# A change to a kernel

A Trainium2 kernel in raw Bass. Each change is traced through the code before it is run; then its result is given, and at the end why.

## The inputs

From the reference program:

~~~python
kernel_name = 'mk_decoder_preln_d1_seqx_r8_14d6cb'
~~~

The reference program's inputs, by name, type and shape:

~~~text
x: float32 [8, 128, 256]
ctx_2048: float32 [8, 128, 256]
L0_attn_W_dq: float32 [256, 128]
L0_attn_W_uq: float32 [128, 224]
L0_attn_W_qr: float32 [128, 32]
L0_attn_W_dkv: float32 [256, 170]
L0_attn_W_ukv: float32 [170, 480]
L0_attn_W_kr: float32 [256, 32]
L0_attn_W_o: float32 [256, 256]
L0_attn_q_ln_w: float32 [128]
L0_attn_q_ln_b: float32 [128]
L0_attn_kv_ln_w: float32 [170]
L0_attn_kv_ln_b: float32 [170]
L0_xattn_Wh: float32 [2, 128, 128]
L0_xattn_wg_w: float32 [256, 256]
L0_xattn_wo_w: float32 [256, 256]
L0_xattn_gn_gamma: float32 [256]
L0_xattn_gn_beta: float32 [256]
L0_ffn_gate_w: float32 [16, 256]
L0_ffn_w_gate_up: float32 [16, 256, 352]
L0_ffn_w_down: float32 [16, 176, 256]
L0_ffn_shared_gate_up: float32 [256, 704]
L0_ffn_shared_down: float32 [352, 256]
~~~

## The kernel

This version passes the check below. Parts that the changes do not touch are left out, as marked.

~~~python
import numpy as np
import concourse.bass as bass
from concourse import mybir
from contextlib import ExitStack
T = 128
B = 8
D = 256
KD = D // 128
H, DH = 16, 16
HN = 14
NOPE = HN * DH
ROPE = (H - HN) * DH
QP = D // 2
KP = 2 * D // 3
KPH = KP // 2
MW = QP + KP + 2 * ROPE
QW = D + ROPE
CH = 4
NC = H // CH
HD = 128
XH = D // HD
E = 16
I = 176
IH = I // 2
SI = 2 * I
SC = 3
MID = 14
SLOTS = 2 * B * T
BLOCKS = (SLOTS + E * (T - 1)) // T
LN_EPS, GN_EPS = 1e-5, 1e-3
MASKED = -1e30
VB = 8 * 2 * DH + DH
DUMMY = SLOTS
RB = 4
PAIRS = B // 2
C_ID, C_ROPE, C_HEAD, C_DECAY = 0, 128, 128 + 4 * DH, 128 + 4 * DH + 8
C_IOTA = C_DECAY + XH * T
C_N = C_IOTA + E
R_THR, R_LOW, R_BLK, R_SLOT, R_TOK, R_DUMMY = (int(v) for v in np.cumsum([0, B, E * E, BLOCKS, T, 2 * B]))
R_RING = R_DUMMY + BLOCKS
R_N = R_RING + RB
def constants():
    c = np.zeros((128, C_N), np.float32)
    p = np.arange(128)
    c[:, C_ID:C_ID + 128] = np.eye(128)
    freqs = (1.0 / 10000.0 ** (np.arange(0, DH, 2, dtype=np.float32) / DH)).astype(np.float32)
    ang = p.astype(np.float32)[:, None] * freqs[None, :]
    cos, sin = np.cos(ang), np.sin(ang)
    c[:, C_ROPE:C_ROPE + 4 * DH] = np.concatenate([cos, cos, cos, cos, -sin, sin, -sin, sin], 1)
    c[:, C_HEAD:C_HEAD + 2] = DH ** -0.5 * (p[:, None] // DH % 2 == np.arange(2)[None, :])
    for h in range(XH):
        expo = (p[None, :] - p[:, None]).astype(np.float64)
        decay = np.where(expo <= 0, (1.0 - 2.0 ** (-5.0 - h)) ** expo, 0.0)
        decay = decay / np.sqrt(decay.sum(-1))[None, :] / np.sqrt(float(HD))
        c[:, C_DECAY + h * T:C_DECAY + (h + 1) * T] = decay.T
    c[:, C_IOTA:C_IOTA + E] = np.arange(E)
    return c
def routing_constants():
    c = np.zeros((128, R_N), np.float32)
    p = np.arange(128)[:, None]
    c[:, R_THR:R_THR + B] = 128.0 * np.arange(B)
    c[:, R_LOW:R_LOW + E * E] = (np.arange(E)[None, :] < np.arange(E)[:, None]).reshape(1, -1)
    c[:, R_BLK:R_BLK + BLOCKS] = np.arange(BLOCKS)
    c[:, R_SLOT:R_SLOT + T] = np.arange(T)
    c[:, R_TOK:R_TOK + B] = T * np.arange(B)
    c[:, R_TOK + B:R_TOK + 2 * B] = p + 1
    c[:, R_RING:R_RING + RB] = RB - 1 - np.arange(RB)
    c[:, R_DUMMY:R_DUMMY + BLOCKS] = DUMMY + T * np.arange(BLOCKS) + p + 1
    return c
def bf16_constants():
    p = np.arange(128)
    c = np.concatenate([np.where(p[None, :] <= p[:, None], 0.0, MASKED), p[:, None] < p[None, :], np.eye(128)], 1)
    return c.astype(mybir.dt.np(mybir.dt.bfloat16))
def decoder_layer(nc, x, x_t, ctx_in, table, table_b, table_r, w_m, w_q, w_kv, w_out, ln_q, ln_kv, wh, wh_t, wg, wo, gn,
                  gate, w_gu, w_dn, s_gu_d, s_dn_d, out):
    f32, bf16, i32 = mybir.dt.float32, mybir.dt.bfloat16, mybir.dt.int32
    ALU, ACT, AX = mybir.AluOpType, mybir.ActivationFunctionType, mybir.AxisListType
    ctx = ExitStack()
    with ctx:
        def sb(name, shape, dt=f32):
            return ctx.enter_context(nc.sbuf_tensor(name, shape, dt))
        def sem(name):
            return ctx.enter_context(nc.semaphore(name))
        ffn_in = nc.dram_tensor("ffn_in", [B * T, D], f32).ap()
        expert_out = nc.dram_tensor("expert_out", [DUMMY + BLOCKS * T, D], f32).ap()
        tab = sb("tab", [128, C_N])
        wm_s = sb("wm_s", [128, KD, MW])
        idf = tab[:, C_ID:C_ID + 128]
        tabr = wm_s[:].rearrange("p k n -> p (k n)")[:, 0:R_N]
        tabb = sb("tabb", [128, 3 * 128], bf16)
        maskb, trib, idb = (tabb[:, i * 128:(i + 1) * 128] for i in range(3))
        onesb = sb("onesb", [128, 128], bf16)
        halfpow = sb("halfpow", [128, 3])
        wq_s = sb("wq_s", [128, QW])
        wkv_s = sb("wkv_s", [KPH, 2, NOPE + D])
        wout_s = sb("wout_s", [128, KD, D])
        lnq_s = sb("lnq_s", [128, 2])
        lnkv_s = sb("lnkv_s", [KPH, 2, 2])
        wh_s = sb("wh_s", [128, XH, HD])
        wg_s = sb("wg_s", [128, KD, D])
        wo_s = sb("wo_s", [128, KD, D])
        gn_s = sb("gn_s", [128, KD, 2])
        gate_s = sb("gate_s", [128, KD, E])
        gu_s = sb("gu_s", [128, KD, E, 2 * I])
        dn_s = sb("dn_s", [IH, 2, E, D])
        sgu_s = sb("sgu_s", [128, KD, 2 * SI])
        x_s = sb("x_s", [128, B, D])
        x1_s = sb("x1_s", [128, B, D])
        qx_s = sb("qx_s", [128, B, 4, T])
        ck_s = sb("ck_s", [128, XH, B, T])
        cv_s = sb("cv_s", [128, B, XH, HD])
        kbd = sb("kbd", [128, 2, 2, 2, T])
        mean_w = sb("mean_w", [128, 128])
        xh = sb("xh", [128, 2, D])
        xT = sb("xT", [128, 2, KD, T])
        lat = sb("lat", [128, 2, QP + KP])
        cqT = sb("cqT", [128, 2, T])
        ckvT = sb("ckvT", [KPH, 2, 2, T])
        qk = sb("qk", [128, 2, 2 * D])
        rope_t = sb("rope_t", [128, 2, 2 * ROPE])
        v_s = sb("v_s", [128, 3, 2, VB])
        qkT = sb("qkT", [128, 2, 4, T])
        mx = sb("mx", [128, 4, CH])
        pr_s = sb("pr_s", [128, 2, CH, T])
        prT = sb("prT", [128, 2, CH, T])
        rden = sb("rden", [128, 2, H])
        den = sb("den", [128, 2, H])
        oT = sb("oT", [128, 2, KD, T])
        xb = sb("xb", [128, 2, D])
        bxT = sb("bxT", [128, 2, KD, T])
        cT = qx_s[:].rearrange("p b k t -> p (b k t)")[:, 0:B * D].rearrange("p (h b t) -> p h b t", h=XH, b=B)
        wht_s, whm_s = bxT[:, 0], bxT[:, 1]
        xTr = gu_s[:, 1, E // 2:, :].rearrange("p e n -> p (e n)")[:, 0:KD * B * T].rearrange(
            "p (k b t) -> p k b t", k=KD, b=B)
        rdx = bxT[:, 1].rearrange("p k t -> p (k t)")
        rdT = bxT[:, 0].rearrange("p k t -> p (k t)")
        st = sb("st", [128, 2, 6])
        ag = sb("ag", [128, 2, 2, 2])
        ve = sb("ve", [128, 2, 2, 1])
        rs = sb("rs", [128, 2, 2, 1])
        agp = sb("agp", [128, 2, 2, 2, 2])
        vep = sb("vep", [128, 2, 2, 2])
        rsp = sb("rsp", [128, 2, 2, 2])
        ag2 = sb("ag2", [128, 2, 2, 2])
        ve2 = sb("ve2", [128, 2, 3])
        rs2 = sb("rs2", [128, 2, 3])
        LX, LX1 = range(2)
        MIX, FFN = range(2)
        bank = [ctx.enter_context(nc.psum_tensor(f"bank{i}", [128, 512], f32)) for i in range(8)]
        NX = 3
        XPARTS = [(0, 1), (1, 3), (3, 8)]
        ld_x = [sem(f"ld_x{i}") for i in range(NX)]
        (ld_table, ld_table_b, ld_w_m, ld_w_q, ld_w_kv, ld_ln, ld_w_out, ld_ctx0, ld_ctx1, ld_wh, ld_wh_t,
         ld_wg_wo, ld_gate, ld_shared, ld_gate_up, ld_down) = [sem(n) for n in (
            "ld_table ld_table_b ld_w_m ld_w_q ld_w_kv ld_ln ld_w_out ld_ctx0 ld_ctx1 ld_wh ld_wh_t ld_wg_wo ld_gate "
            "ld_shared ld_gate_up ld_down").split()]
        ld_table_r, ld_identity, ld_x_t = sem("ld_table_r"), sem("ld_identity"), [sem(f"ld_x_t{i}") for i in range(2)]
        pe_w_mean, dve_centred, dve_latents = sem("pe_w_mean"), sem("dve_centred"), sem("dve_latents")
        dve_block_hot, act_block_numbers, dve_block_numbers = sem("dve_block_hot"), sem("act_block_numbers"), sem("dve_block_numbers")
        set_ones, set_pool, set_mean = sem("set_ones"), sem("set_pool"), sem("set_mean")
        (pe_latents, pe_latents_T, pe_keys_values, pe_queries, pe_qk_T, pe_scores, pe_probs_T,
         pe_weighed, pe_rden_T, pe_attn_out, pe_x1_T, pe_cross_scores) = [sem(n) for n in (
            "pe_latents pe_latents_T pe_keys_values pe_queries pe_qk_T pe_scores pe_probs_T pe_weighed "
            "pe_rden_T pe_attn_out pe_x1_T pe_cross_scores").split()]
        pe_gates, act_gates = sem("pe_gates"), sem("act_gates")
        pe_wh_square, pe_ctx_keys, pe_ctx_values = sem("pe_wh_square"), sem("pe_ctx_keys"), sem("pe_ctx_values")
        chain = sem("chain")
        (dve_x_var, dve_queries, dve_qk_T, dve_row_max, dve_x1, dve_x1_var,
         dve_x1_normed, dve_latents_var, dve_latents_normed, dve_attn_normed, dve_rden) = [sem(n) for n in (
            "dve_x_var dve_queries dve_qk_T dve_row_max dve_x1 dve_x1_var dve_x1_normed "
            "dve_latents_var dve_latents_normed dve_attn_normed dve_rden").split()]
        (act_exp, act_keys_values, act_rden_T, act_probs_T, act_x1_T,
         act_latents, act_wh_square, act_ctx_keys, act_ctx_values) = [sem(n) for n in (
            "act_exp act_keys_values act_rden_T act_probs_T act_x1_T "
            "act_latents act_wh_square act_ctx_keys act_ctx_values").split()]
        (pool_latents_rstd, pool_x1_rstd, pool_rden_spread) = [sem(n) for n in (
            "pool_latents_rstd pool_x1_rstd pool_rden_spread").split()]
        (dve_decayed, pe_mix, dve_mix_var, pool_mix_rstd, dve_mix_normed, pe_mix_T, act_mix_T,
         pool_gated, pe_cross_out, dve_x2_var, pool_x2_rstd, dve_ffn_in, pe_ffn_in_T, act_ffn_in_T,
         pe_logits) = [sem(n) for n in (
            "dve_decayed pe_mix dve_mix_var pool_mix_rstd dve_mix_normed pe_mix_T act_mix_T pool_gated "
            "pe_cross_out dve_x2_var pool_x2_rstd dve_ffn_in pe_ffn_in_T act_ffn_in_T pe_logits").split()]
        dve_x2, pe_shared_up = sem("dve_x2"), sem("pe_shared_up")
        (dve_logits, act_router_exp, dve_top2, pe_counts, dve_block_experts) = [sem(n) for n in (
            "dve_logits act_router_exp dve_top2 pe_counts dve_block_experts").split()]
        dve_slot_hot, pe_slot_table, dve_rows, dma_ffn_in = [sem(n) for n in "dve_slot_hot pe_slot_table dve_rows dma_ffn_in".split()]
        act_shared_silu, dve_shared_hidden, pe_shared_down, dve_shared_added = [sem(n) for n in (
            "act_shared_silu dve_shared_hidden pe_shared_down dve_shared_added").split()]
        dma_gathered = [sem(f"dma_gathered{i}") for i in range(RB)]
        dma_scattered = [sem(f"dma_scattered{i}") for i in range(RB)]
        (pe_block_T, dve_block_T, pe_expert_up, act_expert_silu, dve_hidden, pe_hidden_T, act_hidden_T,
         pe_expert_down, dve_expert_out) = [sem(n) for n in (
            "pe_block_T dve_block_T pe_expert_up act_expert_silu dve_hidden pe_hidden_T act_hidden_T "
            "pe_expert_down dve_expert_out").split()]
        dma_token_outputs = [sem(f"dma_token_outputs{i}") for i in range(B)]
        dve_ring = sem("dve_ring")
        dve_first_sum, dve_second_sum, dma_out = sem("dve_first_sum"), sem("dve_second_sum"), sem("dma_out")
        def carve(t, cols):
            flat, at = t
            t[1] = at + cols
            return flat[:, at:at + cols]
        prr = [pr_s[:].rearrange("p r h t -> p (r h t)"), 0]
        ptr = [prT[:].rearrange("p r h t -> p (r h t)"), 0]
        qtr = [qkT[:].rearrange("p r h t -> p (r h t)"), 0]
        qkr = [qk[:].rearrange("p r t -> p (r t)"), 0]
# ... lines 206 to 238 left out
        sg = carve(spare, SC * 2 * T).rearrange("p (c n) -> p c n", c=SC)
        shT = v_s[:].rearrange("p a b n -> p (a b n)")[:, 0:2 * SC * 2 * T].rearrange("p (r c n) -> p r c n", r=2, c=SC)
        sdn_s = sb("sdn_s", [128, 3, D])
        by = sb("by", [128, RB, D])
# ... lines 243 to 255 left out
        def xpart(b):
            return [i for i, (lo, hi) in enumerate(XPARTS) if lo <= b < hi][0]
# ... lines 258 to 277 left out
            def expert_weights(k, e):
                sp.dma_start(gu_s[:, k, e:e + 4, :],
                             w_gu[e:e + 4, k * 128:(k + 1) * 128, :].rearrange("e p n -> p e n")).then_inc(ld_gate_up, 16)
# ... lines 281 to 307 left out
        def _(pool):
            nc.gpsimd.memset(halfpow[:], -0.5).then_inc(set_pool, 1)
            nc.gpsimd.memset(v_s[:], 0.0).then_inc(set_pool, 1)
            pool.wait_ge(set_pool, 2)
            def rsqrt(kind, b, ready, done):
                pool.wait_ge(ready, b + 1)
                nc.gpsimd.tensor_tensor(rs[:, kind, b % 2, :], ve[:, kind, b % 2, :], halfpow[:, 0:1],
                                        ALU.pow).then_inc(done, 1)
            def rsqrt_latent(b):
                pool.wait_ge(dve_latents_var, b + 1)
                nc.gpsimd.tensor_tensor(rs2[:, b % 2, :], ve2[:, b % 2, :], halfpow[:], ALU.pow).then_inc(pool_latents_rstd, 1)
            def spread_rden(b):
                pool.wait_ge(dve_rden, b + 1)
                if b >= 1:
                    pool.wait_ge(pe_rden_T, b)
                nc.gpsimd.tensor_copy(rdx.rearrange("p (h d) -> p h d", h=H),
                                      rden[:, b % 2, :].unsqueeze(2).to_broadcast([128, H, DH])).then_inc(pool_rden_spread, 1)
            tiles = lambda b: 0 <= b < B
            rsqrt_latent(0)
# ... lines 327 to 336 left out
            def rsqrt_pair(kind, q, ready, done):
                pool.wait_ge(ready, q + 1)
                nc.gpsimd.tensor_tensor(rsp[:, kind, q % 2, :], vep[:, kind, q % 2, :], halfpow[:, 0:2], ALU.pow).then_inc(done, 1)
            def gate_mix(q):
                pool.wait_ge(act_gates, q + 1)
                pool.wait_ge(act_mix_T, q + 1)
                if q >= 2:
                    pool.wait_ge(pe_cross_out, q - 1)
                nc.gpsimd.tensor_tensor(zT[q % 2][:], qx_s[:, 2 * q:2 * q + 2, 0:KD, :].rearrange("p b k t -> p k b t"),
                                        yT[q % 2][:], ALU.mult).then_inc(pool_gated, 1)
# ... lines 347 to 358 left out
            LAG = RB + 3
# ... lines 360 to 373 left out
        def _(pe):
# ... lines 375 to 382 left out
                    last = mm(latent_bank(b)[:, 0:MW], xTr[:, k, b, :], wm_s[:, k, :], start=k == 0, stop=k == KD - 1)
                last.then_inc(pe_latents, 1)
            def weight_mean():
                pe.wait_ge(set_mean, 1)
                pe.wait_ge(ld_w_m, 16)
                for k in range(KD):
                    last = mm(bank[2][:, 0:MW], mean_w[:], wm_s[:, k, :], start=k == 0, stop=k == KD - 1)
                last.then_inc(pe_w_mean, 1)
            def latent_transpose(b):
                pe.wait_ge(dve_latents_normed, b + 1)
                tr(latent_bank(b)[:, 0:T], lat[:, b % 2, 0:QP], idf)
                for k in range(2):
                    last = tr(latent_bank(b)[0:KPH, (k + 1) * T:(k + 2) * T],
                              lat[:, b % 2, QP + k * KPH:QP + (k + 1) * KPH], idf)
                last.then_inc(pe_latents_T, 1)
            def keys_values(b):
                pe.wait_ge(act_latents, b + 1) if b < 2 else pe.wait_ge(dve_latents, b - 1)
                if b == 1:
                    pe.wait_ge(act_keys_values, 1)
                if b == 2:
                    pe.wait_ge(act_ctx_values, 3)
                if b >= 3:
                    pe.wait_ge(dve_x1, b - 2)
                for k in range(2):
                    last = mm(bank[3][:, 0:NOPE + D], ckvT[:, b % 2, k, :], wkv_s[:, k, :], start=k == 0, stop=k == 1)
                last.then_inc(pe_keys_values, 1)
            def queries(b):
                if b >= 4:
                    pe.wait_ge(act_x1_T, b - 3)
                mm(latent_bank(b)[:, 0:QW], cqT[:, b % 2, :], wq_s[:], start=True, stop=True).then_inc(pe_queries, 1)
            def qk_transpose(b):
                pe.wait_ge(dve_queries, b + 1)
                pe.wait_ge(act_keys_values, b + 1)
                if b == 1:
                    pe.wait_ge(act_ctx_keys, 4)
                if b == 2:
                    pe.wait_ge(act_ctx_values, 4)
                for k in range(4):
                    last = tr(qk_bank(b)[:, k * T:(k + 1) * T], qk[:, b % 2, k * 128:(k + 1) * 128], idf)
                last.then_inc(pe_qk_T, 1)
            def mask(b, r):
                if b:
                    pe.wait_ge(act_exp, NC * (b - 1) + r + 1)
                mm(score_bank(r)[:].rearrange("p (h k) -> p h k", h=CH), idb, maskb.unsqueeze(1).to_broadcast([128, CH, T]),
                   start=True, stop=False, skip_group_check=True)
            def scores(b):
                pe.wait_ge(dve_qk_T, b + 1)
                for g in range(2):
                    for r in range(NC):
                        rows = slice(32 * r, 32 * r + 32)
                        last = mm(score_bank(r)[:, g * 2 * T:(g + 1) * 2 * T].rearrange("p (h k) -> p h k", h=2),
                                  qkT[rows, b % 2, g, :], kbd[rows, b % 2, g, :, :], start=False, stop=g == 1,
                                  skip_group_check=True)
                last.then_inc(pe_scores, 1)
            def prob_transpose(n):
                pe.wait_ge(act_exp, n + 1)
                if n >= 1:
                    pe.wait_ge(act_probs_T, n)
                for h in range(CH):
                    last = tr(bank[2][:, h * T:(h + 1) * T], pr_s[:, n % 2, h, :], idf)
                last.then_inc(pe_probs_T, 1)
            def weigh_values(n):
                b, c = n // NC, n % NC
                pe.wait_ge(act_probs_T, n + 1)
                if c == 0:
                    pe.wait_ge(dve_attn_normed, b) if b else pe.wait_ge(act_ctx_keys, 3)
                half, par = c // 2, c % 2
                for h in range(CH):
                    v0 = (4 * half + h) * 2 * DH
                    v0 = VB - DH + v0 if par else v0
                    last = mm(bank[6][2 * DH * h:2 * DH * (h + 1), half * T:(half + 1) * T],
                              v_s[:, b % 3].rearrange("p a n -> p (a n)")[:, v0:v0 + 2 * DH], prT[:, n % 2, h, :],
                              start=c == 0, stop=c == NC - 1, skip_group_check=True)
                last.then_inc(pe_weighed, 1)
            def out_bank(b):
                return bank[3] if b < B - 1 else bank[0]
            def rden_transpose(b):
                pe.wait_ge(pool_rden_spread, b + 1)
                for k in range(KD):
                    last = mm(bank[6][:, (KD + k) * T:(KD + k + 1) * T], rdx[:, k * T:(k + 1) * T], idf,
                              start=False, stop=False, skip_group_check=True)
                last.then_inc(pe_rden_T, 1)
            def out_project(b):
                pe.wait_ge(dve_attn_normed, b + 1)
                pe.wait_ge(dve_qk_T, min(b + 3, B))
                if b == B - 2:
                    pe.wait_ge(act_x1_T, b)
                if b == B - 1:
                    pe.wait_ge(act_exp, NC * B - 2)
                for k in range(KD):
                    last = mm(out_bank(b)[:, 0:D], oT[:, b % 2, k, :], wout_s[:, k, :], start=k == 0, stop=k == KD - 1)
                last.then_inc(pe_attn_out, 1)
            def cross_transpose(b):
                pe.wait_ge(dve_x1_normed, b + 1)
                if b < B - 4:
                    pe.wait_ge(dve_latents, b + 3)
                if b == B - 4:
                    pe.wait_ge(dve_x1, b + 2)
                if b == B - 3:
                    pe.wait_ge(act_x1_T, b)
                for k in range(KD):
                    last = tr(x1T_bank(b)[:, k * T:(k + 1) * T], xb[:, b % 2, k * 128:(k + 1) * 128], idf)
                last.then_inc(pe_x1_T, 1)
            def cross_scores(b):
                pe.wait_ge(act_x1_T, b + 1)
                if b == 0:
                    pe.wait_ge(act_exp, NC * B - 3)
                for h in range(XH):
                    last = mm(bank[7][:, h * T:(h + 1) * T], ck_s[:, h, b, :], qx_s[:, b, XH + h, :],
                              start=b == 0 and h == 0, stop=b == B - 1, skip_group_check=True)
                last.then_inc(pe_cross_scores, 1)
            def wh_square():
                pe.wait_ge(ld_wh_t, 16)
                for h in range(XH):
                    last = mm(bank[7][:, h * HD:(h + 1) * HD], wht_s[:, h, :], wht_s[:, h, :], start=True, stop=True)
                last.then_inc(pe_wh_square, 1)
            def ctx_keys(g, h):
                pe.wait_ge((ld_ctx0, ld_ctx1)[g], 16)
                pe.wait_ge(act_wh_square, 1)
                if g:
                    pe.wait_ge(act_keys_values, 2) if h else pe.wait_ge(dve_queries, 2)
                mm(ctx_key_bank(g, h)[:].rearrange("p (j t) -> p j t", j=4), whm_s[:, h, :], cT[:, h, 4 * g:4 * g + 4, :],
                   start=True, stop=True).then_inc(pe_ctx_keys, 1)
            def ctx_values(g, j):
                if g == 0:
                    pe.wait_ge(ld_wh, 16)
                    pe.wait_ge(act_ctx_keys, j + 1)
                else:
                    pe.wait_ge(act_keys_values, 3) if j else pe.wait_ge(dve_qk_T, 2)
                for u in range(2):
                    for h in range(XH):
                        last = mm(ctx_value_bank(g, j)[:, u * D + h * HD:u * D + (h + 1) * HD],
                                  cT[:, h, 4 * g + 2 * j + u, :], wh_s[:, h, :], start=True, stop=True)
                last.then_inc(pe_ctx_values, 1)
            def gates(q, m):
                if m == 0:
                    pe.wait_ge(act_x1_T, 2 * q + 2)
                    pe.wait_ge(act_gates, q) if q else pe.wait_ge(dve_queries, B)
                for k in range(KD):
                    last = mm(bank[4][:, 2 * m * T:2 * (m + 1) * T], wg_s[:, k, m * 128:(m + 1) * 128],
                              qx_s[:, 2 * q:2 * q + 2, XH + k, :], start=k == 0, stop=k == KD - 1)
                if m == KD - 1:
                    last.then_inc(pe_gates, 1)
            tiles = lambda b: 0 <= b < B
            weight_mean()
            wh_square()
            front_project(0)
            front_project(1)
            ctx_keys(0, 0)
            pe.wait_ge(ld_identity, 16)
            latent_transpose(0)
            ctx_keys(0, 1)
            pe.wait_ge(ld_w_q, 16)
            pe.wait_ge(ld_w_kv, 16)
            keys_values(0)
            queries(0)
            latent_transpose(1)
            ctx_values(0, 0)
            ctx_values(0, 1)
            qk_transpose(0)
            keys_values(1)
            queries(1)
            pe.wait_ge(ld_table_b, 16)
            mask(0, 0)
            pe.wait_ge(act_ctx_values, 2)
            mask(0, 1)
            mask(0, 2)
            pe.wait_ge(dve_qk_T, 1)
            for i in range(B):
                n = NC * i
                mask(i, 3)
                scores(i)
                if tiles(i - 1):
                    prob_transpose(n - 1)
                    weigh_values(n - 2)
                    rden_transpose(i - 1)
                if i == 0:
                    ctx_keys(1, 0)
                    ctx_keys(1, 1)
                if tiles(i + 2):
                    front_project(i + 2)
                if i == 1:
                    ctx_values(1, 1)
                if i == B - 1:
                    cross_transpose(i - 2)
                if i == B - 1:
                    gates(1, 0)
                    gates(1, 1)
                prob_transpose(n)
                if tiles(i - 1):
                    pe.wait_ge(act_rden_T, i)
                    weigh_values(n - 1)
                if tiles(i + 1):
                    qk_transpose(i + 1)
                    mask(i + 1, 0)
                    mask(i + 1, 1)
                prob_transpose(n + 1)
                weigh_values(n)
                if i == 1:
                    pe.wait_ge(ld_w_out, 16)
                if tiles(i - 1):
                    out_project(i - 1)
                if tiles(i + 2):
                    latent_transpose(i + 2)
                if i == 0:
                    ctx_values(1, 0)
                prob_transpose(n + 2)
                weigh_values(n + 1)
                if tiles(i + 1):
                    mask(i + 1, 2)
                if tiles(i - 2) and i < B - 1:
                    cross_transpose(i - 2)
                if tiles(i + 2):
                    keys_values(i + 2)
                    queries(i + 2)
                if i == B - 2:
                    pe.wait_ge(ld_wg_wo, 48)
                    gates(0, 0)
                    gates(0, 1)
                if i == B - 1:
                    gates(2, 0)
                    gates(2, 1)
            prob_transpose(NC * B - 1)
            weigh_values(NC * B - 2)
            weigh_values(NC * B - 1)
            rden_transpose(B - 1)
            cross_transpose(B - 2)
            cross_scores(0)
            cross_scores(1)
            out_project(B - 1)
            for b in range(2, B - 1):
                cross_scores(b)
            cross_transpose(B - 1)
            cross_scores(B - 1)
            gates(3, 0)
            def cross_mix(q):
                pe.wait_ge(dve_decayed, 1)
                o = bank[mix_bank[q]][:].rearrange("p (b h e) -> p b h e", b=2, h=XH)
                for h in range(XH):
                    last = mm(o[:, :, h, :], aT[:, h, :], cv_s[:, 2 * q:2 * q + 2, h, :],
                              start=h == 0, stop=h == XH - 1, skip_group_check=True)
                last.then_inc(pe_mix, 1)
            def mix_transpose(q):
                pe.wait_ge(dve_mix_normed, q + 1)
                if q:
                    pe.wait_ge(act_mix_T, q)
                for b in range(2):
                    for k in range(KD):
                        last = tr(bank[2][:, (2 * k + b) * T:(2 * k + b + 1) * T],
                                  yh[q % 2][:, b, k * 128:(k + 1) * 128], idf)
                last.then_inc(pe_mix_T, 1)
            def cross_out(q):
                pe.wait_ge(pool_gated, q + 1)
                if q >= 2:
                    pe.wait_ge(dve_x2, q - 1)
                for b in range(2):
                    for k in range(KD):
                        last = mm(bank[cross_bank[q % 2]][:, b * D:(b + 1) * D], zT[q % 2][:, k, b, :], wo_s[:, k, :],
                                  start=b == 0 and k == 0, stop=b == 1 and k == KD - 1, skip_group_check=True)
                last.then_inc(pe_cross_out, 1)
            def ffn_transpose(q):
                pe.wait_ge(dve_ffn_in, q + 1)
                if q >= 1:
                    pe.wait_ge(act_ffn_in_T, q)
                for b in range(2):
                    for k in range(KD):
                        last = tr(bank[4][:, (2 * k + b) * T:(2 * k + b + 1) * T],
                                  x1_s[:, 2 * q + b, k * 128:(k + 1) * 128], idf)
                last.then_inc(pe_ffn_in_T, 1)
            def router(q):
                pe.wait_ge(act_ffn_in_T, q + 1)
                for b in (2 * q, 2 * q + 1):
                    for k in range(KD):
                        last = mm(bank[5][:, b * E:(b + 1) * E], xfT[:, k, b, :], gate_s[:, k, :],
                                  start=k == 0, stop=k == KD - 1)
                last.then_inc(pe_logits, 1)
            def shared_up(q, c):
                n, r = SC * q + c, shared_rows(c)
                pe.wait_ge(act_ffn_in_T, q + 1)
# ... lines 662 to 681 left out
            def count_pairs():
# ... lines 683 to 685 left out
                for t in range(B - 1):
                    mm(rank[:, (t + 1) * E:].rearrange("p (t e) -> p t e", e=E), onesb[:],
                       mb[:, t:t + 1, :].to_broadcast([128, B - 1 - t, E]), start=t == 0, stop=False,
                       skip_group_check=True)
                mm(rank, trib, mb[:].rearrange("p t e -> p (t e)"), start=False, stop=True, skip_group_check=True)
                for t in range(B):
                    last = mm(bank[2][:, B * E:(B + 1) * E], onesb[:], mb[:, t, :], start=t == 0, stop=t == B - 1)
# ... lines 693 to 703 left out
            def block_transpose(slot, nth, i):
                pe.wait_ge(dma_gathered[slot], 16 * nth + 16)
                if not (isinstance(i, int) and i < 2):
                    pe.wait_ge(dve_block_T, i - 1)
                for k in range(KD):
                    last = tr(bank[6 + slot % 2][:, k * T:(k + 1) * T], bx[:, slot, k * 128:(k + 1) * 128], idf)
                last.then_inc(pe_block_T, 1)
            def hidden_transpose(i, par):
                pe.wait_ge(dve_hidden, i + 1)
                if not (isinstance(i, int) and i == 0):
                    pe.wait_ge(act_hidden_T, i)
                for k in range(2):
                    last = tr(bank[1][0:IH, k * T:(k + 1) * T], bh[:, par, k * IH:(k + 1) * IH], idf)
                last.then_inc(pe_hidden_T, 1)
            def expert_up(i, par, e):
                pe.wait_ge(dve_block_T, i + 1)
                if not (isinstance(i, int) and i < 2):
                    pe.wait_ge(dve_hidden, i - 1)
                for k in range(KD):
                    last = mm(bank[2 + par][:, 0:2 * I], bxT[:, par, k, :], gu_s[:, k, bass.ds(e, 1), :],
                              start=k == 0, stop=k == KD - 1)
                last.then_inc(pe_expert_up, 1)
            def expert_down(i, par, e):
                pe.wait_ge(act_hidden_T, i + 1)
                for k in range(2):
                    last = mm(bank[4 + par][:, 0:D], bhT[:, par, k, :], dn_s[:, k, bass.ds(e, 1), :],
                              start=k == 0, stop=k == 1)
                last.then_inc(pe_expert_down, 1)
            expert_reg = [pe.alloc_register(f"expert{j}") for j in range(RB)]
            def read_expert(i, slot):
                pe.reg_load(expert_reg[slot], bei[0:1, bass.ds(i, 1)])
            def expert(slot):
                return pe.snap(expert_reg[slot], min_val=0, max_val=E - 1)
            def step(i, j, nth):
                par = j % 2
                block_transpose((j + 3) % RB, nth + (j + 3) // RB, i + 1)
                expert_up(i, par, expert((j + 2) % RB))
                read_expert(i + 1, (j + 3) % RB)
                hidden_transpose(i - 1, 1 - par)
                expert_down(i - 2, par, expert(j % RB))
# ... lines 744 to 771 left out
            shared_down(0)
            shared_up(1, 2)
            shared_up(2, 0)
            slot_table()
            shared_up(2, 1)
            shared_up(2, 2)
            pe.wait_ge(dve_block_experts, 1)
            read_expert(0, 0)
            read_expert(1, 1)
            shared_down(1)
            read_expert(2, 2)
            pe.wait_ge(dve_shared_hidden, 2 * SC + 1)
            block_transpose(0, 0, 0)
            shared_down(2)
            block_transpose(1, 0, 1)
            pe.wait_ge(ld_gate_up, 16 * 8)
            pe.wait_ge(ld_down, 16 * 4)
            expert_up(0, 0, expert(0))
            block_transpose(2, 0, 2)
            pe.wait_ge(dve_shared_added, 2)
            expert_up(1, 1, expert(1))
            hidden_transpose(0, 0)
            FULL = (BLOCKS - 3) // RB
            for nth in range(FULL):
                for j in range(RB):
                    step(nth * RB + (j + 2), j, nth)
                    if nth * RB + (j + 2) == MID:
                        shared_up(PAIRS - 1, 0)
            for i in range(RB * FULL + 2, BLOCKS - 1):
                step(i, i - 2 - RB * FULL, FULL)
            i = BLOCKS - 1
            expert_up(i, i % 2, expert(i % RB))
            hidden_transpose(i - 1, 1 - i % 2)
            expert_down(i - 2, i % 2, expert((i - 2) % RB))
            hidden_transpose(i, i % 2)
            expert_down(i - 1, 1 - i % 2, expert((i - 1) % RB))
            pe.wait_ge(dve_expert_out, i - 1)
            expert_down(i, i % 2, expert(i % RB))
            shared_up(PAIRS - 1, 1)
            shared_up(PAIRS - 1, 2)
            shared_down(PAIRS - 1)
        @block.scalar
        def _(act):
            copy = lambda o, i: nc.scalar.activation(o, i, ACT.Copy)
            def exps(n):
                act.wait_ge(dve_row_max, n + 1)
                if n >= 2:
                    act.wait_ge(pe_probs_T, n - 1)
                if n >= 2 * NC and n % NC == 0:
                    act.wait_ge(dve_rden, n // NC - 1)
                for h in range(CH):
                    d0 = n % NC // 2 * 8 + 2 * h + n % 2
                    last = nc.scalar.activation(pr_s[:, n % 2, h, :], score_bank(n)[:, h * T:(h + 1) * T], ACT.Exp,
                                                bias=mx[:, n % 4, h:h + 1], accum_out=den[:, n // NC % 2, d0:d0 + 1])
                last.then_inc(act_exp, 1)
            def kv_out(b):
                act.wait_ge(pe_keys_values, b + 1)
                if b >= 2:
                    act.wait_ge(pe_qk_T, b - 1)
                if b >= 3:
                    act.wait_ge(pe_weighed, NC * (b - 2))
                copy(qk[:, b % 2, D:D + NOPE], bank[3][:, 0:NOPE])
                copy(v_s[:, b % 3, :, 0:VB - DH].rearrange("p a (h e) -> p a h e", h=8)[:, :, :, 0:DH],
                     bank[3][:, NOPE:NOPE + D].rearrange("p (a h d) -> p a h d", a=2, h=8)).then_inc(act_keys_values, 1)
            def rdT_out(b):
                act.wait_ge(pe_rden_T, b + 1)
                if b >= 1:
                    act.wait_ge(dve_attn_normed, b)
                copy(rdT, bank[6][:, KD * T:2 * KD * T]).then_inc(act_rden_T, 1)
            def prT_out(n):
                act.wait_ge(pe_probs_T, n + 1)
                if n >= 2:
                    act.wait_ge(pe_weighed, n - 1)
                copy(prT[:, n % 2, :, :].rearrange("p k t -> p (k t)"), bank[2][:]).then_inc(act_probs_T, 1)
            def x1T_out(b):
                act.wait_ge(pe_x1_T, b + 1)
                copy(qx_s[:, b, XH:XH + KD, :].rearrange("p k t -> p (k t)"),
                     x1T_bank(b)[:, 0:D]).then_inc(act_x1_T, 1)
            def gates_out(q):
                act.wait_ge(pe_gates, q + 1)
                nc.scalar.activation(qx_s[:, 2 * q:2 * q + 2, 0:KD, :], bank[4][:].rearrange("p (k b t) -> p b k t", k=KD, b=2),
                                     ACT.Relu).then_inc(act_gates, 1)
            def latents_out(b):
                act.wait_ge(pe_latents_T, b + 1)
                nc.scalar.activation(cqT[:, b % 2, :], latent_bank(b)[:, 0:T], ACT.Identity, scale=lnq_s[:, 0:1], bias=lnq_s[:, 1:2])
                for k in range(2):
                    last = nc.scalar.activation(ckvT[:, b % 2, k, :], latent_bank(b)[0:KPH, (k + 1) * T:(k + 2) * T],
                                                ACT.Identity, scale=lnkv_s[:, k, 0:1], bias=lnkv_s[:, k, 1:2])
                last.then_inc(act_latents, 1)
            def wh_square_out():
                act.wait_ge(pe_wh_square, 1)
                copy(whm_s.rearrange("p h n -> p (h n)"), bank[7][:, 0:XH * HD]).then_inc(act_wh_square, 1)
            def ctx_keys_out(g, h):
                act.wait_ge(pe_ctx_keys, XH * g + h + 1)
                copy(ck_s[:, h, 4 * g:4 * g + 4, :].rearrange("p j t -> p (j t)"), ctx_key_bank(g, h)[:]).then_inc(act_ctx_keys, 1)
            def ctx_values_out(g, j):
                act.wait_ge(pe_ctx_values, 2 * g + j + 1)
                copy(cv_s[:, 4 * g + 2 * j:4 * g + 2 * j + 2, :, :].rearrange("p j h t -> p (j h t)"),
                     ctx_value_bank(g, j)[:]).then_inc(act_ctx_values, 1)
            tiles = lambda b: 0 <= b < B
            act.dma_start(xTr[:, :, 0:2, :], x_t[:, :, 0:2, :]).then_inc(ld_x_t[0], 16)
            act.dma_start(tab[:, C_ID:C_ID + 128], table[:, C_ID:C_ID + 128]).then_inc(ld_identity, 16)
            act.dma_start(tab[:, C_ROPE:], table[:, C_ROPE:]).then_inc(ld_table, 16)
            act.dma_start(lnq_s[:], ln_q).then_inc(ld_ln, 16)
            act.dma_start(lnkv_s[:], ln_kv.rearrange("(k p) n -> p k n", p=KPH)).then_inc(ld_ln, 16)
            act.dma_start(wq_s[:], w_q).then_inc(ld_w_q, 16)
            act.dma_start(tabb[:], table_b).then_inc(ld_table_b, 16)
            wh_square_out()
            ctx_keys_out(0, 0)
            act.wait_ge(ld_ln, 32)
            latents_out(0)
            ctx_keys_out(0, 1)
            latents_out(1)
            kv_out(0)
            ctx_values_out(0, 0)
            ctx_values_out(0, 1)
            for i in range(B):
                n = NC * i
                if tiles(i + 1):
                    kv_out(i + 1)
                if tiles(i - 1):
                    prT_out(n - 1)
                if i == 0:
                    ctx_keys_out(1, 0)
                if i == 1:
                    ctx_values_out(1, 1)
                exps(n)
                if i == 0:
                    ctx_keys_out(1, 1)
                if i == B - 1:
                    x1T_out(i - 2)
                    gates_out(1)
                if tiles(i - 1):
                    rdT_out(i - 1)
                exps(n + 1)
                prT_out(n)
                exps(n + 2)
                if i == 0:
                    ctx_values_out(1, 0)
                prT_out(n + 1)
                exps(n + 3)
                prT_out(n + 2)
                if tiles(i - 2) and i < B - 1:
                    x1T_out(i - 2)
                if i == B - 2:
# ... lines 917 to 932 left out
            def xfT_out(q):
                act.wait_ge(pe_ffn_in_T, q + 1)
                copy(xfT[:, :, 2 * q:2 * q + 2, :], bank[4][:].rearrange("p (k b t) -> p k b t", k=KD, b=2)).then_inc(act_ffn_in_T, 1)
            def shared_silu(q, c):
                n, r = SC * q + c, shared_rows(c)
                act.wait_ge(pe_shared_up, n + 1)
                if q:
                    act.wait_ge(dve_shared_hidden, n - SC + 1)
                nc.scalar.activation(sg[0:r, c, :], shared_bank(q, c)[0:r, 0:2 * T], ACT.Silu).then_inc(act_shared_silu, 1)
            def block_numbers():
                act.wait_ge(dve_block_hot, 1)
                nc.scalar.activation(num_b[:, 1], num, ACT.Copy, scale=tabr[:, R_TOK + B:R_TOK + B + 1]).then_inc(act_block_numbers, 1)
# ... lines 945 to 960 left out
            for c in range(SC):
                shared_silu(2, c)
            def silu(i, par, first=False):
                act.wait_ge(pe_expert_up, i + 1)
                if not first:
                    act.wait_ge(dve_hidden, i - 1)
                nc.scalar.activation(bs[:, par, :], bank[2 + par][:, 0:I], ACT.Silu).then_inc(act_expert_silu, 1)
            def hT_out(i, par, first=False):
                act.wait_ge(pe_hidden_T, i + 1)
                if not first:
                    act.wait_ge(pe_expert_down, i - 1)
                copy(bhT[:, par, :, :].rearrange("p k t -> p (k t)"), bank[1][0:IH, 0:2 * T]).then_inc(act_hidden_T, 1)
            silu(0, 0, True)
            hT_out(0, 0, True)
            silu(1, 1, True)
            hT_out(1, 1, True)
            for i in range(2, BLOCKS):
                silu(i, i % 2)
# ... lines 979 to 987 left out
        def _(dve):
            V = nc.vector
            count = [0]
            def link(ins):
                count[0] += 1
                ins.then_inc(chain, 1)
                dve.wait_ge(chain, count[0])
            def variance(kind, b, src, eps, done):
                link(V.bn_stats(st[:, 0, :], src))
                link(V.bn_aggr(ag[:, kind, b % 2, :], st[:, 0, :]))
                V.tensor_scalar_add(ve[:, kind, b % 2, :], ag[:, kind, b % 2, 1:2], eps).then_inc(done, 1)
            def normalize(kind, b, o, src):
                return V.tensor_scalar(o, src, ag[:, kind, b % 2, 0:1], rs[:, kind, b % 2, :], ALU.subtract, ALU.mult)
            def x_variance(b):
                dve.wait_ge(ld_x[xpart(b)], 16)
                link(V.bn_stats(st[:, 0, :], x_s[:, b, :]))
                link(V.bn_aggr(ag[:, LX, b % 2, :], st[:, 0, :]))
                V.tensor_scalar_add(ve2[:, b % 2, 2:3], ag[:, LX, b % 2, 1:2], LN_EPS).then_inc(dve_x_var, 1)
            def row_max(n):
                dve.wait_ge(pe_scores, n // NC + 1)
                if n >= 4:
                    dve.wait_ge(act_exp, n - 3)
                V.tensor_reduce(mx[:, n % 4, :], score_bank(n)[:].rearrange("p (h k) -> p h k", h=CH), op=ALU.max,
                                axis=AX.X, negate=True).then_inc(dve_row_max, 1)
            def qk_out(b):
                dve.wait_ge(pe_qk_T, b + 1)
# ... lines 1014 to 1021 left out
            def rope(which, src, dst, done, scale=None):
                t = rope_t[:, which, :]
                cs = tab[:, C_ROPE:C_ROPE + 2 * ROPE]
                if scale is None:
                    link(V.tensor_tensor(t, src, cs, ALU.mult))
                else:
                    link(V.scalar_tensor_tensor(t, src, scale, cs, ALU.mult, ALU.mult))
                V.tensor_tensor(dst, t[:, 0:ROPE], t[:, ROPE:2 * ROPE], ALU.add).then_inc(done, 1)
            def q_out(b):
                dve.wait_ge(pe_queries, b + 1)
                if b >= 2:
                    dve.wait_ge(pe_qk_T, b - 1)
                link(V.tensor_copy(qk[:, b % 2, 0:NOPE], latent_bank(b)[:, 0:NOPE]))
                rope(0, latent_bank(b)[:, NOPE:NOPE + 2 * ROPE], qk[:, b % 2, NOPE:D], dve_queries)
# ... lines 1036 to 1053 left out
            def latents_out(b):
                dve.wait_ge(pe_latents_T, b + 1)
                dve.wait_ge(pe_queries, b - 1)
                V.tensor_scalar(cqT[:, b % 2, :], latent_bank(b)[:, 0:T], lnq_s[:, 0:1], lnq_s[:, 1:2], ALU.mult, ALU.add)
                for k in range(2):
                    last = V.tensor_scalar(ckvT[:, b % 2, k, :], latent_bank(b)[0:KPH, (k + 1) * T:(k + 2) * T],
                                           lnkv_s[:, k, 0:1], lnkv_s[:, k, 1:2], ALU.mult, ALU.add)
                last.then_inc(dve_latents, 1)
            def centre_weights():
                dve.wait_ge(pe_w_mean, 1)
                for k in range(KD):
                    V.tensor_tensor(wm_s[:, k, :], wm_s[:, k, :], bank[2][:, 0:MW], ALU.subtract).then_inc(dve_centred, 1)
            def denominators(b):
                dve.wait_ge(act_exp, NC * (b + 1))
                if b >= 2:
                    dve.wait_ge(pool_rden_spread, b - 1)
                V.reciprocal(rden[:, b % 2, :], den[:, b % 2, :]).then_inc(dve_rden, 1)
            def out_normalize(b):
                dve.wait_ge(pe_weighed, NC * (b + 1))
                dve.wait_ge(act_rden_T, b + 1)
                if b >= 2:
                    dve.wait_ge(pe_attn_out, b - 1)
                V.tensor_tensor(oT[:, b % 2, :, :].rearrange("p k t -> p (k t)"), bank[6][:, 0:D], rdT, ALU.mult).then_inc(dve_attn_normed, 1)
            def residual_attention(b):
                dve.wait_ge(pe_attn_out, b + 1)
                V.tensor_tensor(x1_s[:, b, :], bank[3 if b < B - 1 else 0][:, 0:D], x_s[:, b, :], ALU.add).then_inc(dve_x1, 1)
            def x1_variance(b):
                dve.wait_ge(dve_x1, b + 1)
                variance(LX1, b, x1_s[:, b, :], LN_EPS, dve_x1_var)
            def x1_normalize(b):
                dve.wait_ge(pool_x1_rstd, b + 1)
                if b >= 2:
                    dve.wait_ge(pe_x1_T, b - 1)
                normalize(LX1, b, xb[:, b % 2, :], x1_s[:, b, :]).then_inc(dve_x1_normed, 1)
# ... lines 1088 to 1137 left out
            def variance_pair(kind, q, src, eps, done):
                V.bn_stats(st[:, 0, :], src[:, 0, :])
                link(V.bn_stats(st[:, 1, :], src[:, 1, :]))
                V.bn_aggr(agp[:, kind, q % 2, 0, :], st[:, 0, :])
                link(V.bn_aggr(agp[:, kind, q % 2, 1, :], st[:, 1, :]))
                V.tensor_scalar_add(vep[:, kind, q % 2, :], agp[:, kind, q % 2, :, 1], eps).then_inc(done, 1)
            def normalize_pair(kind, q, o, src):
                for b in range(2):
                    last = V.tensor_scalar(o[:, b, :], src[:, b, :], agp[:, kind, q % 2, b, 0:1],
                                           rsp[:, kind, q % 2, b:b + 1], ALU.subtract, ALU.mult)
                return last
            mixed = lambda q: bank[mix_bank[q]][:].rearrange("p (b d) -> p b d", b=2)
            def mix_variance(q):
                dve.wait_ge(pe_mix, q + 1)
                if q >= 2:
                    dve.wait_ge(dve_mix_normed, q - 1)
                variance_pair(MIX, q, mixed(q), GN_EPS, dve_mix_var)
            def mix_normalize(q):
                dve.wait_ge(pool_mix_rstd, q + 1)
                if q >= 2:
                    dve.wait_ge(pe_mix_T, q - 1)
                normalize_pair(MIX, q, yh[q % 2][:], mixed(q)).then_inc(dve_mix_normed, 1)
            def ffn_variance(q):
                dve.wait_ge(pe_cross_out, q + 1)
                V.tensor_tensor(x_s[:, 2 * q:2 * q + 2, :].rearrange("p b d -> p (b d)"), bank[cross_bank[q % 2]][:],
                                x1_s[:, 2 * q:2 * q + 2, :].rearrange("p b d -> p (b d)"), ALU.add).then_inc(dve_x2, 1)
                dve.wait_ge(dve_x2, q + 1)
                if q >= 2:
                    dve.wait_ge(dve_ffn_in, q - 1)
                variance_pair(FFN, q, x_s[:, 2 * q:2 * q + 2, :], LN_EPS, dve_x2_var)
            def ffn_normalize(q):
                dve.wait_ge(pool_x2_rstd, q + 1)
                normalize_pair(FFN, q, x1_s[:, 2 * q:2 * q + 2, :], x_s[:, 2 * q:2 * q + 2, :]).then_inc(dve_ffn_in, 1)
            def shared_mul(q, c):
                n, r = SC * q + c, shared_rows(c)
                dve.wait_ge(act_shared_silu, n + 1)
                if q >= 2:
                    dve.wait_ge(pe_shared_down, q - 1)
                V.tensor_tensor(shT[0:r, q % 2, c, :], shared_bank(q, c)[0:r, 2 * T:4 * T], sg[0:r, c, :],
                                ALU.mult).then_inc(dve_shared_hidden, 1)
            def shared_add(q):
                dve.wait_ge(pe_shared_down, q + 1)
                pair = x_s[:, 2 * q:2 * q + 2, :].rearrange("p b d -> p (b d)")
                V.tensor_tensor(pair, bank[shared_out(q)][:], pair, ALU.add).then_inc(dve_shared_added, 1)
# ... lines 1182 to 1208 left out
            def best(k):
                link(V.reduce_max(top_w[k], prob, AX.X))
                link(V.tensor_tensor(t128[:, 0], prob, wide(top_w[k]), ALU.is_lt))
                link(V.scalar_tensor_tensor(t128[:, 1], t128[:, 0], float(E), iota, ALU.mult, ALU.add))
                link(V.tensor_reduce(top_i[k], t128[:, 1], op=ALU.min, axis=AX.X))
                link(V.tensor_tensor(oh[:, k], iota, wide(top_i[k]), ALU.is_equal))
# ... lines 1215 to 1272 left out
            shared_add(1)
            def bT_out(i, par, first=False):
                dve.wait_ge(pe_block_T, i + 1)
                if not first:
                    dve.wait_ge(pe_expert_up, i - 1)
                V.tensor_copy(bxT[:, par, :, :].rearrange("p k t -> p (k t)"), bank[6 + par][:, 0:D]).then_inc(dve_block_T, 1)
            def h_mul(i, par, first=False):
                dve.wait_ge(act_expert_silu, i + 1)
                if not first:
                    dve.wait_ge(pe_hidden_T, i - 1)
                V.tensor_tensor(bh[:, par, :], bank[2 + par][:, I:2 * I], bs[:, par, :], ALU.mult).then_inc(dve_hidden, 1)
            def y_out(i, par, slot, nth):
                dve.wait_ge(pe_expert_down, i + 1)
                if not (isinstance(i, int) and i < RB):
                    dve.wait_ge(dma_scattered[slot], 16 * nth)
                V.tensor_copy(by[:, slot, :], bank[4 + par][:, 0:D]).then_inc(dve_expert_out, 1)
            bT_out(0, 0, True)
            shared_add(2)
            bT_out(1, 1, True)
            h_mul(0, 0, True)
            bT_out(2, 0)
            h_mul(1, 1, True)
            for i in range(2, RB + 2):
                bT_out(i + 1, (i + 1) % 2)
                y_out(i - 2, i % 2, i - 2, 0)
                h_mul(i, i % 2)
            FULL = (BLOCKS - 3 - RB) // RB
# ... lines 1300 to 1313 left out
            def weigh_pair(t):
                dve.wait_ge(dve_shared_added, min(t // 2 + 1, PAIRS - 1))
                for k in range(2):
                    for u in (t, t + 1):
                        dve.wait_ge(dve_first_sum, u + 1) if k else dve.wait_ge(dma_token_outputs[u], 16)
                        V.scalar_tensor_tensor(x_s[:, u, :], yg[u][:, k, :], top_w[k][:, u:u + 1], x_s[:, u, :],
                                               ALU.mult, ALU.add).then_inc(dve_second_sum if k else dve_first_sum, 1)
# ... lines 1321 to 1328 left out
def kernel(**inputs):
# ... lines 1330 to 1334 left out
    def by_quadrant(w):
        lead = w.shape[0]
        return w.reshape(lead, 2, 2, 2, 2, DH)
    def swapped(w):
        return w.reshape(w.shape[0], -1, 2, DH // 2)[:, :, ::-1, :].reshape(w.shape)
    a = "L0_attn_"
    arrays = {
# ... lines 1342 to 1364 left out
    }
    nc = _bacc.Bacc("TRN2", target_bir_lowering=False, num_devices=1)
    feed, args = {}, []
    for name, v in arrays.items():
        v = _np.ascontiguousarray(v)
        feed[f"in_{name}"] = v
        args.append(nc.dram_tensor(f"in_{name}", v.shape, _mybir.dt.from_np(v.dtype), kind="ExternalInput").ap())
    args.append(nc.dram_tensor("out_0", (B, T, D), _mybir.dt.float32, kind="ExternalOutput").ap())
# ... lines 1373 to 1376 left out
~~~

## The check

Each version is built for the chip and then run in the instruction-level simulator with its race detector on. The run must end, and the outputs must be finite and agree with the reference within bounds. A version can fail by a data race, a semaphore race, a deadlock, NaN or inf, wrong values, a read of memory that it has not written, or a refusal by the build. The simulator fills memory that was never written with NaN and refuses most reads of bytes that still belong to an earlier tile.

## Change 1, to the kernel above

~~~diff
--- before.py
+++ after.py
@@ -32,6 +32,7 @@
 VB = 8 * 2 * DH + DH
 DUMMY = SLOTS
 RB = 4
+PR = 4
 PAIRS = B // 2
 C_ID, C_ROPE, C_HEAD, C_DECAY = 0, 128, 128 + 4 * DH, 128 + 4 * DH + 8
 C_IOTA = C_DECAY + XH * T
@@ -122,7 +123,7 @@
         qkT = sb("qkT", [128, 2, 4, T])
         mx = sb("mx", [128, 4, CH])
         pr_s = sb("pr_s", [128, 2, CH, T])
-        prT = sb("prT", [128, 2, CH, T])
+        prT = sb("prT", [128, PR, CH, T])
         rden = sb("rden", [128, 2, H])
         den = sb("den", [128, 2, H])
         oT = sb("oT", [128, 2, KD, T])
@@ -451,7 +452,7 @@
                     v0 = (4 * half + h) * 2 * DH
                     v0 = VB - DH + v0 if par else v0
                     last = mm(bank[6][2 * DH * h:2 * DH * (h + 1), half * T:(half + 1) * T],
-                              v_s[:, b % 3].rearrange("p a n -> p (a n)")[:, v0:v0 + 2 * DH], prT[:, n % 2, h, :],
+                              v_s[:, b % 3].rearrange("p a n -> p (a n)")[:, v0:v0 + 2 * DH], prT[:, n % PR, h, :],
                               start=c == 0, stop=c == NC - 1, skip_group_check=True)
                 last.then_inc(pe_weighed, 1)
             def out_bank(b):
@@ -460,7 +461,7 @@
                 pe.wait_ge(pool_rden_spread, b + 1)
                 for k in range(KD):
                     last = mm(bank[6][:, (KD + k) * T:(KD + k + 1) * T], rdx[:, k * T:(k + 1) * T], idf,
-                              start=False, stop=False, skip_group_check=True)
+                              start=False, stop=False, is_transpose=True, skip_group_check=True)
                 last.then_inc(pe_rden_T, 1)
             def out_project(b):
                 pe.wait_ge(dve_attn_normed, b + 1)
@@ -554,7 +555,6 @@
                 scores(i)
                 if tiles(i - 1):
                     prob_transpose(n - 1)
-                    weigh_values(n - 2)
                     rden_transpose(i - 1)
                 if i == 0:
                     ctx_keys(1, 0)
@@ -571,13 +571,13 @@
                 prob_transpose(n)
                 if tiles(i - 1):
                     pe.wait_ge(act_rden_T, i)
+                    weigh_values(n - 2)
                     weigh_values(n - 1)
                 if tiles(i + 1):
                     qk_transpose(i + 1)
                     mask(i + 1, 0)
                     mask(i + 1, 1)
                 prob_transpose(n + 1)
-                weigh_values(n)
                 if i == 1:
                     pe.wait_ge(ld_w_out, 16)
                 if tiles(i - 1):
@@ -587,6 +587,7 @@
                 if i == 0:
                     ctx_values(1, 0)
                 prob_transpose(n + 2)
+                weigh_values(n)
                 weigh_values(n + 1)
                 if tiles(i + 1):
                     mask(i + 1, 2)
@@ -840,9 +841,9 @@
                 copy(rdT, bank[6][:, KD * T:2 * KD * T]).then_inc(act_rden_T, 1)
             def prT_out(n):
                 act.wait_ge(pe_probs_T, n + 1)
-                if n >= 2:
-                    act.wait_ge(pe_weighed, n - 1)
-                copy(prT[:, n % 2, :, :].rearrange("p k t -> p (k t)"), bank[2][:]).then_inc(act_probs_T, 1)
+                if n >= PR:
+                    act.wait_ge(pe_weighed, n - PR + 1)
+                copy(prT[:, n % PR, :, :].rearrange("p k t -> p (k t)"), bank[2][:]).then_inc(act_probs_T, 1)
             def x1T_out(b):
                 act.wait_ge(pe_x1_T, b + 1)
                 copy(qx_s[:, b, XH:XH + KD, :].rearrange("p k t -> p (k t)"),
~~~

### Trace

1. The hunks, in order.
 - `PR = 4`: a new constant.
 - `prT = sb("prT", [128, PR, CH, T])`: the slots go from 2 to 4. `ptr` flattens this tensor for later carving.
 - `weigh_values`: the moving operand becomes `prT[:, n % PR, h, :]`; it writes bank 6.
 - `rden_transpose`: gains `is_transpose=True`; it writes bank 6 columns 256..511 from `rdx` and `idf`.
 - Main PE loop: `weigh_values(n - 2)` moves from before `rden_transpose(i - 1)` to after `pe.wait_ge(act_rden_T, i)`. `weigh_values(n)` moves from after `prob_transpose(n + 1)` to after `prob_transpose(n + 2)`.
 - `prT_out`: slot `n % PR`; the wait becomes `pe_weighed >= n - PR + 1` from n = 4.

2. Name and slots. `PR` is defined at module level before use. n = 0, 1, 2, 3 write slots 0..3 without a `pe_weighed` wait, and each slot is new. `weigh_values(n)` waits `act_probs_T >= n + 1`, so slot n % 4 is written before it is read. The writer and the reader both use `n % PR`.

3. Is a slot overwritten while still read? `prT_out(4)` waits `pe_weighed >= 1`, which is weigh(0), the last reader of slot 0. `prT_out(18)` waits 15, which is weigh(14), slot 2. `prT_out(31)` waits 28, which is weigh(27), slot 3. PE issues weigh in the order 0, 1, 2, ..., 31 in the new program: the end of trip i gives n and n+1, the middle of trip i+1 gives n+2 and n+3, and the tail gives 30 and 31. The Trainium skill's TensorE page says matmuls complete in program order, so the count names the right matmul.

4. Space. `prT` goes from 2·4·128·4 = 4096 to 8192 bytes per partition. The printed tensors sum as follows.
 - tab 1888, wm_s 2896, tabb and onesb 1024, halfpow 12, wq_s 1152, wkv_s 3840, wout_s 2048, the ln tables 24, wh_s 1024, wg_s and wo_s 4096, gn_s and gate_s 144: 18148.
 - gu_s 45056, dn_s 32768, sgu_s 5632: 101604.
 - x_s and x1_s 16384, qx_s 16384, ck_s and cv_s 16384, kbd 4096, mean_w 512: 155364.
 - xh 2048, xT 2048, lat 2384, cqT 1024, ckvT 2048, qk 4096, rope_t 512, v_s 6528, qkT 4096, mx 64, pr_s 4096, old prT 4096, rden and den 256, oT, xb and bxT 6144, statistics 320: 195124.
 - sdn_s 3072 and by 4096: 202292; with the growth 206388.
 Against about 208 KiB, about 6,400 bytes remain. Lines 206 to 238 and 243 to 255 may allocate more, so the total is not formed; what is printed fits.

5. Aliases carved from `prT`. `carve` slices the flat view from column 0 onward, so any carved tile keeps its offset, which now lies in slots 0 and 1. Those slots are last read by weigh(28) and weigh(29) instead of 30 and 31, so a wait that covered the old last reader also covers the new one. The carve lines themselves are left out.

6. Transpose flags and the written bits in bank 6. Before the change, the order in trip i was weigh(n-2) with c = 2, then rden, then weigh(n-1) with c = 3, which adds to columns 128..255. Could a transpose that clears the bank's bits make c = 3 overwrite c = 2? The skill's PSUM page says 1- and 2-byte transposes clear bits whatever their flag; these operands are fp32, and for fp32 it says only that the outputs' bits get set. Both behaviours can be tested on the new order: weigh(n-4) c = 0, weigh(n-3) c = 1, rden(i-1), weigh(n-2) c = 2, weigh(n-1) c = 3.
 - With bits kept: c = 0 has `start=c == 0` on four outputs of 32 partitions each, so all four quadrants of the bank are cleared. Columns 256..511 have clear bits, so rden overwrites. Columns 128..255 are clear, so c = 2 overwrites and c = 3 adds.
 - With bits cleared by the transpose: columns 0..127 already hold c = 0 plus c = 1, and clearing leaves the data. c = 2 overwrites, c = 3 adds.
 The result is right in either case, and the relocation of weigh(n-2) is exactly what makes it so.

7. Last tile: the tail runs weigh(30), weigh(31), then `rden_transpose(B - 1)`. Nothing accumulates for that tile afterwards. For trip i = 1, rden(0) follows weigh(0) and weigh(1) from the end of trip 0, as required.

8. Operand legality: output f32 in PSUM, `rdx` f32 [128, 128], `idf` f32 [128, 128]; out = rdx.T @ I, the same product as before. Input and output dtypes match, which the PSUM page asks of a transpose. The definition of `mm` is not printed; it takes keywords such as `skip_group_check`. Whether it passes `is_transpose` on is not visible.

9. Bank 6 conflicts. ACT reads columns 256..511 in `copy(rdT, bank[6][:, KD * T:2 * KD * T])`. Moved weigh(n-2) writes the same bank; it stands after `pe.wait_ge(act_rden_T, i)`, so ACT has finished. DVE reads bank 6 in `out_normalize(i-1)` after `pe_weighed >= 4i`, which is weigh(n-1). The next PE writer of bank 6 is weigh(n), c = 0, with `pe.wait_ge(dve_attn_normed, b)`, b = i. rden(i) comes a trip later, behind that wait. In the tail, weigh(30) and weigh(31) precede rden(7), whose reader waits `pe_rden_T >= 8`. No pair is left open.

10. Deadlock, middle trip i = 3, n = 12.
 - ACT: kv_out(4) needs `pe_weighed >= 8`, i.e. weigh(7), which PE issued in the middle of trip 2. prT_out(11) needs 8. exps(12) needs row_max only plus earlier transposes. rdT_out(2) needs `pe_rden_T >= 3` and `dve_attn_normed >= 2`; PE issues rden(2) before prob_transpose(12).
 - PE then passes `act_rden_T >= 3`, runs weigh(10) and weigh(11), releasing out_normalize(2) at count 12.
 - prT_out(12) needs weigh(8), prT_out(13) needs weigh(9), both from the end of trip 2. prT_out(14) needs weigh(10), middle of trip 3, before prob_transpose(14).
 - prob_transpose(14) needs exps(14) and prT_out(13); exps(14) needs prob_transpose(12). None needs weigh(12), which PE now issues later.
 No cycle arises.

11. Trip 0: weigh(0) waits `act_ctx_keys >= 3`, met by ctx_keys_out(1, 0) early on ACT. It now follows `ctx_values(1, 0)`, which waits `dve_qk_T >= 2`; qk_transpose(1) was already issued before prob_transpose(1). prT_out(2), ACT's last copy of the trip, needs no weigh. Trip 7: prT_out(30) needs 27, weigh(26), middle of trip 7; prT_out(31) needs 28, same place. Both precede the tail.

12. `out_project(i - 1)` waits `dve_attn_normed >= i`, fed by weigh(n-1), still earlier on PE. `v_s` slot reuse is guarded by `pe_weighed >= NC * (b - 2)`, met by count and not by position. `oT` and `rdx` waits are untouched. The DVE main loop is left out; the printed DVE wait on `pe_weighed` is only at multiples of 4, whose release point in PE's order is the same call site as before.

13. Weighing. The riskiest new access is the fp32 transpose into bank 6 between accumulation halves; it is closed by weigh(n-2) now standing after `pe.wait_ge(act_rden_T, i)`, with half 0 complete beforehand. What remains is the unformed space total and the unseen `mm`; the printed lines show no fault. The forecast is a pass.

Verdict before the run: it passes the check (chance of passing: 87 in 100).

### Result

The version passed the check. It also gave the right result on a Trainium2 chip.

## Why change 1 passed

A near version failed with a data race:

~~~text
PsumBankConflict: PSUM bank conflict (core 0): PE WRITE(bank6) and the earlier Activation READ(bank6) both use PSUM bank 6, partitions 0-31, and nothing orders them: the earlier instruction is Activation instruction #53 and engine PE is only synchronized with Activation instructions through #52.
Prior Instruction I-3030 : ACT Activation wait:S[pe_rden_T]>=1 out=[dt.float32@bxT_set:[[512, 128], [1, 256]]] in=[dt.float32@bank6_set+256:[[512, 128], [1, 256]], 0, 1, 0] func=ActivationFunctionType.Copy  update:S[act_rden_T]++1
[cut]
~~~

From that version to this one:

~~~diff
--- before.py
+++ after.py
@@ -571,6 +571,6 @@
                 prob_transpose(n)
                 if tiles(i - 1):
+                    pe.wait_ge(act_rden_T, i)
                     weigh_values(n - 2)
-                    pe.wait_ge(act_rden_T, i)
                     weigh_values(n - 1)
                 if tiles(i + 1):
~~~

The easiest place to break was bank 6 around `rdT_out`. ACT copies `bank[6][:, KD * T:2 * KD * T]` (columns 256 to 511), while `weigh_values` writes columns 0 to 255 of the same bank. Disjoint columns do not help: the Trainium skill's PSUM page says two engines on one bank and 32-partition quadrant at once collide, and the message applies the same rule.

Change 1 puts `weigh_values(n - 2)` after `rden_transpose(i - 1)`, so ACT may be reading when it is issued. In this version `pe.wait_ge(act_rden_T, i)` stands before it. In the near version that line came between the two weighings, and `weigh_values(n - 2)` had only `act_probs_T`, which an earlier ACT copy meets.

The message names ACT #53, `wait:S[pe_rden_T]>=1`, which is `rdT_out(0)` in trip i = 1, with PE synchronized only through #52. The PE instruction is cut; likely it is head 0 of `weigh_values(2)`, since partitions 0-31 fit. #52 is likely the last activation of `exps(4)`, for which `prob_transpose(4)` waits.

The four `prT` slots hold because `prT_out` waits `pe_weighed >= n - PR + 1`. Half 0 is complete before the transpose and half 1 begins after it, or, for the last tile, both are complete before it, so the sums survive whether or not the fp32 transpose clears written bits.

The trace in hindsight. The forecast was right, and for the right cause. Step 9 decided it: moved `weigh_values(n - 2)` "stands after `pe.wait_ge(act_rden_T, i)`, so ACT has finished".

Step 10 is false in "exps(12) needs row_max only plus earlier transposes". With n = 12, `n >= 2 * NC and n % NC == 0` holds, so it also waits `dve_rden >= 2`. `denominators(1)` meets that after `act_exp >= 8`, so no cycle follows.

Step 4 left the space total open, step 8 the unseen `mm`, and step 5 the left-out carve lines. The run settles that the kernel builds, accepts `is_transpose=True` and passes with those aliases. It does not settle which written-bit behaviour in step 6 holds, as both give the same sums.

To carry over. When a matmul is moved past a transpose into the same PSUM bank, check that the wait on the engine evacuating that transpose stands before the first moved matmul, even if the columns are disjoint.
